# A change to a kernel

A Trainium2 kernel in raw Bass. Each change is traced through the code before it is run; then its result is given, and at the end why.

## The inputs

From the reference program:

~~~python
kernel_name = 'mk_decoder_postln_d1_seqx_r8_9449c5'
~~~

The reference program's inputs, by name, type and shape:

~~~text
x: float32 [32, 64, 128]
ctx_1024: float32 [32, 64, 128]
mask_BxS2_bf1: bool [32, 64]
L0_attn_beta: float32 [16]
L0_attn_Wq: float32 [128, 128]
L0_attn_bq: float32 [128]
L0_attn_Wk: float32 [128, 128]
L0_attn_bk: float32 [128]
L0_attn_Wv: float32 [128, 128]
L0_attn_bv: float32 [128]
L0_attn_Wo: float32 [128, 128]
L0_attn_bo: float32 [128]
L0_xattn_W_q: float32 [128, 128]
L0_xattn_W_kv: float32 [128, 256]
L0_xattn_W_c: float32 [128, 128]
L0_ffn_w_gate: float32 [128, 8]
L0_ffn_c_fc: float32 [8, 128, 384]
L0_ffn_c_proj: float32 [8, 192, 128]
~~~

## The kernel

This version passes the check below. Parts that the changes do not touch are left out, as marked.

~~~python
from contextlib import ExitStack
import numpy as np
import concourse.bass as bass
from concourse import mybir
ALU = mybir.AluOpType
ACT = mybir.ActivationFunctionType
AX = mybir.AxisListType
F32 = mybir.dt.float32
BF16 = mybir.dt.bfloat16
U32 = mybir.dt.uint32
U8 = mybir.dt.uint8
S, B, C = 32, 64, 128
N = S * B
H, D = 16, 8
T = 128
NT = N // T
CT = 4
CH = CT * T
NC = N // CH
# ... lines 20 to 27 left out
UW = UT * T
E, K2, CAP = 8, 2, 512
F = 192
FR = F - 128
ROW = C + 2
EPS = 1e-5
# ... lines 34 to 42 stand in the diff
HEAD_MAJOR = (8 * (P_ // 64) + P_ % 8) * D + (P_ % 64) // 8
def constants():
    k = np.zeros((128, K_COLS), np.float32)
    k[:, K_ID:K_ID + 128] = np.eye(128)
    k[:, K_TRI:K_TRI + 128] = np.triu(np.ones((128, 128)), 1)
    s = np.arange(S)
    k[:, K_CAUSAL:K_CAUSAL + S] = (s[None, :] >= (np.arange(128) % S)[:, None])
    w = (1.0 / np.float32(10000.0) ** (np.arange(1, D + 1, 2, dtype=np.float32) / np.float32(D))).astype(np.float32)
    d = HEAD_MAJOR % D
    angle = np.arange(1, B + 1, dtype=np.float32)[None, :] * w[d // 2][:, None]
    sign = np.where(d % 2 == 0, -1.0, 1.0)[:, None]
    scale = 1.0 / np.sqrt(np.float64(D))
    k[:, K_COSQ:K_COSQ + B] = np.cos(angle) * scale
    k[:, K_SINQ:K_SINQ + B] = np.sin(angle) * sign * scale
# ... lines 57 to 63 stand in the diff
        part = bits.view(np.float32)[0]
        for p in (r, 64 + r):
            k[p, K_COEF:K_COEF + 3] = (1.0, part, -part)
        rest -= np.float64(part)
    assert rest == 0
    k[:, K_COEF + 3] = EPS
    k[:, K_SLOT:K_SLOT + J] = (P_[:, None] % 8 == np.arange(J)[None, :])
    k[:, K_NEG:K_NEG + H] = -1.0 * (P_[:, None] % H == np.arange(H)[None, :])
    dest = (np.arange(NT)[None, :, None] * T + np.arange(T)[:, None, None] + N * np.arange(K2)[None, None, :])
    blank = np.zeros((128, ROW), np.float32)
    blank.view(np.uint32)[:, C] = int(UNUSED)
    return k, dest.astype(np.uint32).reshape(128, NT * K2), blank
def decoder_layer(nc, xT_d, ctxT_d, mask_d, maskT_d, cols_d, w1_d, w2_d, wg_d, fc_d, proj_d, const_d, dest_d, blank_d, out):
    with ExitStack() as ctx:
        def sb(name, shape, dt=F32):
            return ctx.enter_context(nc.sbuf_tensor(name, shape, dt))
        def sem(name):
            return ctx.enter_context(nc.semaphore(name))
        slots_d = nc.dram_tensor("slots_d", (E * CAP, ROW), F32, kind="Internal").ap()
        picks_d = nc.dram_tensor("picks_d", (K2 * N, C), F32, kind="Internal").ap()
# ... lines 84 to 88 left out
        wg = sb("wg", [128, E])
        fc = sb("fc", [128, E, 2 * F])
        pj0 = sb("pj0", [128, E, C])
        pj1 = sb("pj1", [128, E, C])
        cst = sb("cst", [128, K_COLS])
# ... lines 94 to 96 left out
        dest = sb("dest", [128, NT, K2], U32)
        blank = sb("blank", [128, ROW])
        tri = sb("tri", [128, 128], BF16)
        ones = sb("ones", [128, 128], BF16)
# ... lines 101 to 113 left out
        x2T = sb("x2T", [128, CH])
# ... lines 115 to 117 left out
        stats = sb("stats", [128, 3 * NT, 6])
        mv = sb("mv", [128, 3 * NT, 2])
# ... lines 120 to 140 left out
        xrow = early[:, 0:NT * K2 * ROW].rearrange("p (t k n) -> p t k n", t=NT, k=K2)
# ... lines 142 to 148 left out
        ys = [wflat[:, YB + e * CT * C:YB + (e + 1) * CT * C].rearrange("p (j n) -> p j n", j=CT) for e in range(YS)]
        xeT = [ra[:, 0, :], ra[:, 1, :]]
        sil = [soft[:, 2 * i:2 * i + 2, :] for i in range(2)]
        hid = [work[:, 2 * i:2 * i + 2, :] for i in range(2)]
        vflat = VB[:, :, :, :, :].rearrange("p a x g v -> p (a x g v)")
        Y = [vflat[:, k * NT * C:(k + 1) * NT * C].rearrange("p (t c) -> p t c", c=C) for k in range(2)]
        Z = vflat[:, 2 * NT * C:3 * NT * C].rearrange("p (t c) -> p t c", c=C)
        R = vflat[:, 3 * NT * C:4 * NT * C].rearrange("p (t c) -> p t c", c=C)
        gl = sb("gl", [128, CT, E])
# ... lines 158 to 171 stand in the diff
        PB = ctx.enter_context(nc.psum_tensor("PB", [128, 2, 512], F32))
        P4, P5, P6, P7 = (ctx.enter_context(nc.psum_tensor(f"P{i}", [128, 512], F32))[:, :] for i in (4, 5, 6, 7))
        PS2 = [PA, PB]
        ld_x = [sem(f"ld_x{c}") for c in range(NC)]
        ld_wqk, ld_wvo, ld_cst, ld_cols = sem("ld_wqk"), sem("ld_wvo"), sem("ld_cst"), sem("ld_cols")
        ld_ctx, ld_w2, ld_mask, ld_mcol, ld_dest, ld_blank = (
            sem(n) for n in ("ld_ctx", "ld_w2", "ld_mask", "ld_mcol", "ld_dest", "ld_blank"))
        ld_wg, ld_fc, ld_pj, init_d = sem("ld_wg"), sem("ld_fc"), sem("ld_pj"), sem("init_d")
        z_wide = [sem(f"z_wide{i}") for i in range(2)]
        z_vb = [sem(f"z_vb{i}") for i in range(2)]
        z_pj, vn_ones, ones_ready = sem("z_pj"), sem("vn_ones"), sem("ones_ready")
        pe_bias, bias_ready, sc_ready, xb_ready = sem("pe_bias"), sem("bias_ready"), sem("sc_ready"), sem("xb_ready")
        rows_ready, mcol_ready = sem("rows_ready"), sem("mcol_ready")
        act_chain, dve_chain, pool_chain = sem("act_chain"), sem("dve_chain"), sem("pool_chain")
        widened_pool = sem("widened_pool")
        widened = [sem(f"widened{i}") for i in range(2)]
        pe_qk, pe_v, pe_s1, pe_pv1, pe_out1, pe_t1 = (sem(n) for n in ("pe_qk", "pe_v", "pe_s1", "pe_pv1", "pe_out1", "pe_t1"))
        sp_abs, sp_lin, sp_exp, sp_ln, sp_w, sp_done = (sem(n) for n in ("sp_abs", "sp_lin", "sp_exp", "sp_ln", "sp_w", "sp_done"))
        v_copied = sem("v_copied")
        vb1_in = [sem(f"vb1_in{i}") for i in range(2)]
        vb2_in = [sem(f"vb2_in{i}") for i in range(2)]
        p1_ready, rden1, o_norm1, o_ready1 = sem("p1_ready"), sem("rden1"), sem("o_norm1"), sem("o_ready1")
        mv1, r01, shift1, norm1, x1T_ready = sem("mv1"), sem("r01"), sem("shift1"), sem("norm1"), sem("x1T_ready")
        pe_k, k_evac, k_done, pe_q, q_evac, q_done, pe_q0, q0_mul, q0_done = (
            sem(n) for n in ("pe_k", "k_evac", "k_done", "pe_q", "q_evac", "q_done", "pe_q0", "q0_mul", "q0_done"))
        pe_s2, max_ready, pe_sub, exp_done, pt_ready, pe_pv2 = (
# ... lines 198 to 205 stand in the diff
            sem(n) for n in ("pe_te", "xeT_ready", "pe_h", "sil_ready", "hid_ready", "pe_y", "ys_ready"))
        picked = [sem(f"picked{e}") for e in range(E)]
        y_in = [sem(f"y_in{c}") for c in range(NC)]
        mv3, r03, shift3, norm3, last_half = sem("mv3"), sem("r03"), sem("shift3"), sem("norm3"), sem("last_half")
        y_sum, stored = sem("y_sum"), sem("stored")
        def col(a, b=None):
            return cst[:, a:(a + 1 if b is None else b)]
        ident = cst[:, K_ID:K_ID + 128]
# ... lines 214 to 223 stand in the diff
        def table(key_col):
            return cst[:, None, key_col:key_col + B].to_broadcast([128, CH // B, B])
        def by_s(ap):
# ... lines 227 to 238 stand in the diff
                                            bounds_check=E * CAP - 1, oob_is_err=False).then_inc(scattered, 16)
        def expert_psum(e):
            if e % 2:
                return PB[:, 0, :], PB[:, 1, :], P5[:, :]
            return PA[:, 0, :], PA[:, 1, :], P6[:, :]
        block = ctx.enter_context(nc.Block())
        @block.sync
        def _(sp):
# ... lines 247 to 252 left out
            def widen(w):
# ... lines 254 to 260 left out
                elif w < NC + 2:
# ... lines 262 to 266 left out
            def place1(c):
                sp.wait_ge(v_copied, c + 1)
# ... lines 269 to 276 left out
            def place2(c):
                b = (c + 1) % 2
                sp.wait_ge(v_copied, NC + c + 1)
# ... lines 280 to 306 left out
            sp.wait_ge(scattered, 16 * NT * K2)
            for e in range(E):
                sp.dma_start(et[e][:, :, :], slots_d[e * CAP:(e + 1) * CAP, :].rearrange("(p j) n -> p j n", j=CT)).then_inc(et_in[e], 16)
            for e in range(E):
                sp.wait_ge(picked[e], 16 * CT)
            for c in range(NC):
                for k in range(K2):
                    sp.dma_start(Y[k][:, c * CT:(c + 1) * CT, :],
                                 picks_d[k * N + c * CH:k * N + (c + 1) * CH, :].rearrange("(t p) n -> p t n", p=T)).then_inc(y_in[c], 16)
# ... lines 316 to 325 left out
        def _(pool):
            chain = [0]
            def link(ins):
                chain[0] += 1
                ins.then_inc(pool_chain, 1)
                pool.wait_ge(pool_chain, chain[0])
            def softplus_rest(c, r):
# ... lines 333 to 336 left out
                pool.tensor_tensor(wbuf[n], ebuf[n], wbuf[n], ALU.add).then_inc(sp_w, 1)
            def rope_sum(s, cos, sin, dst):
                pool.tensor_tensor(by_s(ra[:, s, :]), by_s(ra[:, s, :]), table(cos), ALU.mult)
                link(pool.tensor_tensor(by_s(rb[:, s, :]), by_s(rb[:, s, :]), table(sin), ALU.mult))
                return pool.tensor_tensor(dst, ra[:, s, :], rb[:, s, :], ALU.add)
# ... lines 342 to 346 left out
            def rope_q(c):
                pool.wait_ge(q_evac, 2 * c)
# ... lines 349 to 363 left out
            pool.tensor_scalar(nrow[:, :], mask8, col(K_COEF + 2), col(K_COEF + 1), ALU.mult, ALU.add).then_inc(rows_ready, 1)
            pool.wait_ge(ld_mcol, 16)
            pool.tensor_scalar(mcol[:, :], mcol8[:, :], 1.0, 0.0, ALU.mult, ALU.add).then_inc(mcol_ready, 1)
            for c in range(NC):
                rope_k(c)
            rope_q(1)
            rope_q(2)
            for b in range(2):
# ... lines 372 to 379 stand in the diff
                    pool.indirect_dma_start(out=picks_d, out_offset=bass.IndirectOffsetOnAxis(ap=et[e][:, j, C:C + 1].bitcast(U32), axis=0),
                                            in_=ys[e % YS][:, j, :], in_offset=None,
                                            bounds_check=K2 * N - 1, oob_is_err=False).then_inc(picked[e], 16)
            for c in range(NC):
                pool.wait_ge(y_in[c], 32)
                pool.tensor_tensor(Z[:, c * CT:(c + 1) * CT, :], Y[0][:, c * CT:(c + 1) * CT, :], Y[1][:, c * CT:(c + 1) * CT, :], ALU.add).then_inc(y_sum, 1)
        @block.scalar
        def _(act):
            chain = [0]
            def link(ins):
                chain[0] += 1
                ins.then_inc(act_chain, 1)
                act.wait_ge(act_chain, chain[0])
            act.dma_start(cols[:, :], cols_d).then_inc(ld_cols, 16)
            act.dma_start(cst[:, :], const_d).then_inc(ld_cst, 16)
            act.preload_act_table_set("natural_log_exp_and_others")
            act.wait_ge(ld_cols, 16)
            link(act.activation(scol[:, 3:4], cols[:, 0:1], ACT.Exp, scale=-1.0))
            link(act.mul(scol[:, 0:1], scol[:, 3:4], float(D) ** -0.5))
# ... lines 399 to 401 left out
            def softplus(c, r):
# ... lines 403 to 407 left out
                act.activation(xlin[n], QK_BANK[n], ACT.Identity, scale=scol[:, 0:1], bias=scol[:, 1 + r:2 + r]).then_inc(sp_lin, 1)
                if n == 0:
                    act.wait_ge(pe_bias, 1)
                    act.activation(obias[:, :], PB[:, 1, 0:1], ACT.Identity, bias=cols[:, 3:4]).then_inc(bias_ready, 1)
                act.wait_ge(sp_abs, n + 1)
                act.activation(ebuf[n], ebuf[n], ACT.Exp, scale=-1.0).then_inc(sp_exp, 1)
                act.wait_ge(sp_exp, n + 1)
                act.activation(lbuf[n], ebuf[n], ACT.Ln, bias=1.0).then_inc(sp_ln, 1)
            def v_copy(n, bank):
# ... lines 417 to 423 left out
                act.copy(vn[:, n % 2, :, :, 0:D], bank[:, :].rearrange("p (i h d) -> p i h d", i=CT, h=H)).then_inc(v_copied, 1)
            def norm1_start(u):
# ... lines 426 to 429 left out
                act.activation(r0[:, a:b], lnv[:, a:b], ACT.Exp, scale=-0.5).then_inc(r01, 1)
# ... lines 431 to 439 left out
            def x1T_copy(u):
# ... lines 441 to 445 left out
                act.copy(dst, P6[:, 0:UW].rearrange("p (b s) -> p b s", s=S)).then_inc(x1T_ready, 1)
            def k_copy(c, half):
# ... lines 448 to 452 left out
                act.copy((ra, rb)[half][:, c % 2, :], (P6 if c == 0 else P7)[:, :]).then_inc(k_evac, 1)
            def q_copy(c, half):
# ... lines 455 to 459 left out
                act.copy((ra, rb)[half][:, (c + 1) % 2, :], P6[:, :]).then_inc(q_evac, 1)
# ... lines 461 to 464 left out
            act.dma_start(mask8, mask_d.to_broadcast([128, N])).then_inc(ld_mask, 16)
# ... lines 466 to 473 left out
            act.dma_start(dest[:, :, :], dest_d.rearrange("p (t k) -> p t k", k=K2)).then_inc(ld_dest, 16)
            for k in range(2, NU + 5):
# ... lines 476 to 496 left out
                if k == 5:
                    act.wait_ge(ld_blank, 16)
                    act.dma_start(slots_d.rearrange("(p j) n -> p j n", p=128),
                                  blank[:, None, :].to_broadcast([128, E * CAP // 128, ROW])).then_inc(init_d, 16)
                if k == 6:
                    act.dma_start(picks_d.rearrange("(p j) n -> p j n", p=128),
                                  blank[:, None, 0:C].to_broadcast([128, K2 * N // 128, C])).then_inc(init_d, 16)
            def exp2(t):
                act.wait_ge(pe_sub, t + 1)
                if t == 0:
                    act.wait_ge(mcol_ready, 1)
                if t >= 2:
# ... lines 509 to 536 stand in the diff
                for c in due(k, 1):
                    if c + 1 < NC:
                        q_copy(c + 1, 1)
                for c in due(k, 3):
                    if c < 2:
# ... lines 542 to 553 stand in the diff
                    act.dma_start(wg[:, :], wg_d).then_inc(ld_wg, 16)
                if k == 8:
                    for b in range(2):
                        act.wait_ge(widened[b], widened_count(NC + b))
                    act.dma_start(pj1[64:128, :, :], proj_d[:, 128:F, :].rearrange("e p n -> p e n")).then_inc(ld_pj, 16)
# ... lines 559 to 562 left out
            def xeT_copy(e):
# ... lines 564 to 566 left out
                act.copy(xeT[e % 2], P4[:, :]).then_inc(xeT_ready, 1)
# ... lines 568 to 574 left out
            def weigh(e):
# ... lines 576 to 578 left out
                for j in range(CT):
                    act.activation(ys[e % YS][:, j, :], P7[:, j * C:(j + 1) * C], ACT.Copy,
                                   scale=et[e][:, j, C + 1:C + 2]).then_inc(ys_ready, 1)
# ... lines 582 to 591 left out
            for c in range(NC + 1):
                if c < NC:
# ... lines 594 to 596 left out
                    act.activation(r0[:, a:b], lnv[:, a:b], ACT.Exp, scale=-0.5).then_inc(r03, 1)
# ... lines 598 to 603 left out
        def _(pe):
            def project_qk(n):
# ... lines 606 to 611 left out
                if n == 7:
                    pe.wait_ge(v_copied, 2)
# ... lines 614 to 684 left out
            def project_k(c, half):
# ... lines 686 to 689 left out
                elif c == 1 and half == 0:
                    pe.wait_ge(v_copied, NC)
                else:
                    pe.wait_ge(k_evac, 2 * c + half)
                pe.matmul((P6 if c == 0 else P7)[:, :], w2[:, 2 + half, :], ctxT[:, c * CH:(c + 1) * CH], start=True, stop=True).then_inc(pe_k, 1)
# ... lines 695 to 702 left out
            pe.wait_ge(v_copied, 1)
            project_v(1, P7)
            project_qk(6)
            for k in range(NU + 4):
# ... lines 707 to 722 left out
                if k == 4:
                    pe.wait_ge(v_copied, 3)
# ... lines 725 to 730 left out
                if k == NU + 1:
                    pe.wait_ge(v_copied, NC + 1)
# ... lines 733 to 735 left out
            def project_q0(hf):
# ... lines 737 to 739 left out
                else:
                    pe.wait_ge(v_copied, NC + 2)
                for half in range(2):
                    bank = ((P4, P5), (P6, P7))[hf][half]
                    pe.matmul(bank[:, 0:CH // 2], w2[:, half, :], x1T[:, hf * CH // 2:(hf + 1) * CH // 2],
                              start=True, stop=True).then_inc(pe_q0, 1)
            def project_q(c, half):
                if half:
                    pe.wait_ge(q_evac, 2 * c - 1)
                elif c == 1:
                    pe.wait_ge(q0_done, 2)
# ... lines 751 to 775 stand in the diff
                if t >= 2:
                    pe.wait_ge(exp_done, t - 1)
                for r in range(R2):
                    for q in range(2):
                        a = t * T + q * B
                        pe.matmul(PS2[t % 2][64 * q:64 * q + 64, r, :], ones[64 * r:64 * r + 64, 0:64],
                                  nrow[64 * r:64 * r + 64, None, a:a + B].to_broadcast([64, J, B]), start=True, stop=False)
                if t in (0, 2):
                    pe.wait_ge(q0_done, 1 + t // 2)
                elif i == 0:
# ... lines 786 to 788 left out
                for r in range(R2):
                    for q in range(2):
                        a = i * T + q * B
# ... lines 792 to 795 left out
            def subtract(t):
                pe.wait_ge(max_ready, t + 1)
                for r in range(R2):
                    for a in range(G):
                        ps = slice(32 * a, 32 * a + 32)
                        ins = pe.matmul(PS2[t % 2][ps, r, :], mT[ps, t % 2, :],
                                        negE[ps, r * J:(r + 1) * J, None].to_broadcast([32, J, B]), start=False, stop=True,
                                        skip_group_check=True)
                ins.then_inc(pe_sub, 1)
            def values2(t):
# ... lines 806 to 811 left out
                else:
                    pe.wait_ge(q0_done, 2)
                for i in range(I):
                    for k in range(2):
                        for g in range(G):
                            h = I * g + i
# ... lines 818 to 857 stand in the diff
            project_q0(1)
            for k in range(NT + 8):
                if k < NT:
                    scores2(k)
# ... lines 862 to 877 stand in the diff
                    if c + 1 < NC:
                        project_q(c + 1, 1)
                for c in due(k, 2):
                    if c < 2:
                        pe.wait_ge(q_evac, 2 * (c + 1))
                        project_v(NC + 2 + c, P6)
            def turn_rows(e):
# ... lines 885 to 887 left out
                for j in range(CT):
                    ins = pe.transpose(P4[:, j * T:(j + 1) * T], et[e][:, j, 0:C], ident)
# ... lines 890 to 902 left out
            def expert_out(e):
# ... lines 904 to 908 left out
                for j in range(CT):
                    o = P7[:, j * C:(j + 1) * C]
                    pe.matmul(o, hid[e % 2][:, 0, j * T:(j + 1) * T], pj0[:, e, :], start=True, stop=False)
                    ins = pe.matmul(o, hid[e % 2][:, 1, j * T:(j + 1) * T], pj1[:, e, :], start=False, stop=True)
# ... lines 913 to 923 left out
        def _(dve):
            chain = [0]
            def link(ins):
                chain[0] += 1
                ins.then_inc(dve_chain, 1)
                dve.wait_ge(dve_chain, chain[0])
# ... lines 930 to 932 left out
            def softplus(c, r):
# ... lines 934 to 948 left out
                dve.tensor_tensor((qs, ks)[r][c % 2], xlin[n], wbuf[n], ALU.add).then_inc(sp_done, 1)
            def causal(u):
# ... lines 951 to 955 left out
                dve.tensor_tensor(P1[u % 2][:, :, :, :, :].rearrange("p r i j s -> p (r i j) s"),
                                  PA[:, :, :].rearrange("p r (a s) -> p (r a) s", s=S),
                                  cst[:, None, K_CAUSAL:K_CAUSAL + S].to_broadcast([128, R2 * UT * J, S]), ALU.mult).then_inc(p1_ready, 1)
            def tail1(u):
                pv = PB[:, u % 2, 0:UT * I * G * V9].rearrange("p (a g v) -> p a g v", g=G, v=V9)
                dve.wait_ge(pe_pv1, u + 1)
                dve.reciprocal(rden[:, u % 2, :, :], pv[:, :, :, D]).then_inc(rden1, 1)
# ... lines 963 to 971 left out
            def moments1(u):
# ... lines 973 to 976 left out
                for i in range(UT):
                    dve.bn_aggr(mv[:, UT * u + i, :], stats[:, UT * u + i, :]).then_inc(mv1, 1)
            def newton(a, b):
                link(dve.tensor_tensor(r1[:, a:b], r0[:, a:b], r0[:, a:b], ALU.mult))
                link(dve.scalar_tensor_tensor(r1[:, a:b], mv[:, a:b, 1], EPS, r1[:, a:b], ALU.add, ALU.mult))
                link(dve.tensor_scalar(r1[:, a:b], r1[:, a:b], -0.5, 1.5, ALU.mult, ALU.add))
                link(dve.tensor_tensor(rstd[:, a:b], r1[:, a:b], r0[:, a:b], ALU.mult))
                return dve.scalar_tensor_tensor(shift[:, a:b], mv[:, a:b, 0], -1.0, rstd[:, a:b], ALU.mult, ALU.mult)
            def newton1(u):
                dve.wait_ge(r01, u + 1)
                newton(UT * u, UT * (u + 1)).then_inc(shift1, 1)
            def residual1(c):
                dve.wait_ge(bias_ready, 1)
                dve.wait_ge(ld_x[c], 16)
                dve.tensor_scalar(xb[:, c * CH:(c + 1) * CH], xT[:, c * CH:(c + 1) * CH], obias[:, 0:1], None, ALU.add).then_inc(xb_ready, 1)
# ... lines 992 to 998 left out
            for k in range(NU + 3):
# ... lines 1000 to 1010 left out
                    softplus(3, 0)
                if k == 4:
                    softplus(3, 1)
                if 3 <= k <= NU + 2:
                    newton1(k - 3)
# ... lines 1016 to 1026 stand in the diff
            for hf in range(2):
                ba, bb = ((P4, P5), (P6, P7))[hf]
                w = CH // 2
                cos, sin = (cst[:, None, a:a + B].to_broadcast([128, w // B, B]) for a in (K_COSQ, K_SINQ))
                ta, tb = soft[:, 0, hf * w:(hf + 1) * w], soft[:, 1, hf * w:(hf + 1) * w]
                dve.wait_ge(pe_q0, 2 * hf + 1)
                dve.tensor_tensor(by_s(ta), by_s(ba[:, 0:w]), cos, ALU.mult).then_inc(q0_mul, 1)
                dve.wait_ge(pe_q0, 2 * hf + 2)
                dve.tensor_tensor(by_s(tb), by_s(bb[:, 0:w]), sin, ALU.mult).then_inc(q0_mul, 1)
                dve.wait_ge(q0_mul, 2 * hf + 2)
                dve.tensor_tensor(qT2[:, 0, hf * w:(hf + 1) * w], ta, tb, ALU.add).then_inc(q0_done, 1)
            dve.wait_ge(q0_done, 2)
            pv = pv2.rearrange("p (i g v) -> p i g v", i=I, g=G)
            def weight_sums(t):
                dve.wait_ge(pe_pv2, t + 1)
                dve.reciprocal(rden[:, t % 2, 0:I, :], pv[:, :, :, D]).then_inc(rden2, 1)
            def divide(t):
                dve.wait_ge(rden2, t + 1)
                dve.tensor_tensor(O[:, t % 2, 0, :, :, :].rearrange("p g i d -> p i g d"), pv[:, :, :, 0:D],
                                  rden[:, t % 2, 0:I, :, None].to_broadcast([128, I, G, D]), ALU.mult).then_inc(o_norm2, 1)
# ... lines 1047 to 1063 stand in the diff
                b = t % 2
                dve.wait_ge(pe_s2, t + 1)
                link(dve.tensor_reduce(mx2[:, b, :], scores_of(t), AX.X, ALU.max))
                link(dve.tensor_copy(mparts[:, b, 0:H], mx2[:, b, :]))
                link(dve.tensor_tensor(mparts[:, b, H:2 * H], mx2[:, b, :], mparts[:, b, 0:H], ALU.subtract))
                if t >= 2:
                    dve.wait_ge(pe_sub, t - 1)
                dve.transpose(mT[:, b, :], mparts[:, b, :]).then_inc(max_ready, 1)
            def turn_probs(t):
                dve.wait_ge(exp_done, t + 1)
# ... lines 1074 to 1114 stand in the diff
                if 1 <= k <= NT:
                    turn_probs(k - 1)
                if 2 <= k <= NT + 1:
# ... lines 1118 to 1134 stand in the diff
            for e in range(E):
                pa, pg, pm = expert_psum(e)
                dve.wait_ge(sil_ready, e + 1)
                if e >= 2:
                    dve.wait_ge(pe_y, e - 1)
                dve.tensor_tensor(hid[e % 2][:, 0, :], sil[e % 2][:, 0, :], pg, ALU.mult)
                dve.tensor_tensor(hid[e % 2][64:128, 1, :], sil[e % 2][64:128, 1, :], pm[64:128, :], ALU.mult).then_inc(hid_ready, 1)
            for c in range(NC + 1):
                if c < NC:
                    dve.wait_ge(y_sum, c + 1)
                    a, b = c * CT, (c + 1) * CT
                    link(dve.tensor_tensor(Z[:, a:b, :], Z[:, a:b, :], xrow[:, a:b, 0, 0:C], ALU.add))
                    for t in range(a, b):
                        ins = dve.bn_stats(stats[:, 2 * NT + t, :], Z[:, t, :])
                    link(ins)
                    for t in range(a, b):
                        dve.bn_aggr(mv[:, 2 * NT + t, :], stats[:, 2 * NT + t, :]).then_inc(mv3, 1)
                if c:
                    dve.wait_ge(r03, c)
                    newton(2 * NT + (c - 1) * CT, 2 * NT + c * CT).then_inc(shift3, 1)
            dve.wait_ge(shift3, NC)
            for t in range(NT - CT // 2, NT):
                dve.tensor_scalar(R[:, t, :], Z[:, t, :], mv[:, 2 * NT + t, 0:1], rstd[:, 2 * NT + t:2 * NT + t + 1],
                                  ALU.subtract, ALU.mult).then_inc(last_half, 1)
def _lay_out(i):
    f = lambda n: np.asarray(i[n])
    p, swap = HEAD_MAJOR, HEAD_MAJOR ^ 1
    wq, wkv = f("L0_xattn_W_q"), f("L0_xattn_W_kv")
    wk, wv = wkv[:, :C], wkv[:, C:]
    fc = f("L0_ffn_c_fc")
    fc = np.concatenate([fc[:, :, 0:128], fc[:, :, F:F + 128], fc[:, :, 128:F], fc[:, :, F + 128:]], axis=2)
    k, dest, blank = constants()
    mask = np.ascontiguousarray(f("mask_BxS2_bf1")).view(np.uint8).reshape(N)
# ... lines 1168 to 1194 left out
~~~

## The check

Each version is built for the chip and then run in the instruction-level simulator with its race detector on. The run must end, and the outputs must be finite and agree with the reference within bounds. A version can fail by a data race, a semaphore race, a deadlock, NaN or inf, wrong values, a read of memory that it has not written, or a refusal by the build. The simulator fills memory that was never written with NaN and refuses most reads of bytes that still belong to an earlier tile.

## Change 1, to the kernel above

~~~diff
--- before.py
+++ after.py
@@ -34,9 +34,11 @@
 SP_SLOTS, POOL_SLOTS = range(0, 4), range(4, J)
 YS = 6
 UNUSED = 1e6
+GROUPS = [(0, 4), (4, 4), (8, 4), (12, 2), (14, 2)]
+NG = len(GROUPS)
 K_ID, K_TRI, K_CAUSAL = 0, 128, 256
 K_COSQ, K_SINQ, K_COSK, K_SINK = 288, 352, 416, 480
-K_RANK, K_BASE, K_COEF, K_SLOT = 544, 552, 560, 564
+K_RANK, K_BASE, K_LIM, K_COEF, K_SLOT = 544, 552, 560, 568, 572
 K_NEG = K_SLOT + J
 K_COLS = K_NEG + H
 P_ = np.arange(C)
@@ -57,7 +59,8 @@
     k[:, K_COSK:K_COSK + B] = np.cos(angle)
     k[:, K_SINK:K_SINK + B] = np.sin(angle) * sign
     k[:, K_RANK:K_RANK + E] = E - np.arange(E)
-    k[:, K_BASE:K_BASE + E] = CAP * np.arange(E)
+    k[0, K_BASE:K_BASE + E] = CAP * np.arange(E)
+    k[:, K_LIM:K_LIM + E] = CAP * (np.arange(E) + 1)
     rest = np.float64(-1e9)
     for r in range(3):
         bits = np.array([rest], np.float32).view(np.uint32) & np.uint32(0xFFFF0000)
@@ -158,14 +161,14 @@
         ge = sb("ge", [128, CT, E])
         gs = sb("gs", [128, CT, E])
         g1 = sb("g1", [128, CT])
-        gm = sb("gm", [128, K2, CT])
+        gm = sb("gm", [128, CT])
         gt = sb("gt", [128, CT, E])
         pick = sb("pick", [128, K2, CT, E])
-        mem = sb("mem", [128, CT + 1, E], BF16)
-        carry = [sb(f"carry{i}", [128, E]) for i in range(2)]
+        mem = sb("mem", [128, CT, E], BF16)
+        taken = sb("taken", [128, NG, E], BF16)
+        base = sb("base", [128, E], BF16)
         pos = sb("pos", [128, CT, E])
         pp = sb("pp", [128, K2, CT, E])
-        psel = sb("psel", [128, K2, CT])
         over = sb("over", [128, CT, E])
         slot = sb("slot", [128, NT, K2], U32)
         PA = ctx.enter_context(nc.psum_tensor("PA", [128, 2, 512], F32))
@@ -198,8 +201,8 @@
             sem(n) for n in ("pe_s2", "max_ready", "pe_sub", "exp_done", "pt_ready", "pe_pv2"))
         rden2, o_norm2, o_ready2, pe_out2, mv2, r02, shift2, norm2 = (
             sem(n) for n in ("rden2", "o_norm2", "o_ready2", "pe_out2", "mv2", "r02", "shift2", "norm2"))
-        pe_t2, x2T_ready, pe_gate, gate_sub, gate_exp, mem_ready, pe_cum, slot_ready = (
-            sem(n) for n in ("pe_t2", "x2T_ready", "pe_gate", "gate_sub", "gate_exp", "mem_ready", "pe_cum", "slot_ready"))
+        pe_t2, x2T_ready, pe_gate, gate_sub, gate_exp, mem_ready, taken_ready, pe_cum, slot_ready = (
+            sem(n) for n in ("pe_t2", "x2T_ready", "pe_gate", "gate_sub", "gate_exp", "mem_ready", "taken_ready", "pe_cum", "slot_ready"))
         scattered = sem("scattered")
         et_in = [sem(f"et_in{e}") for e in range(E)]
         pe_te, xeT_ready, pe_h, sil_ready, hid_ready, pe_y, ys_ready = (
@@ -214,10 +217,15 @@
         QK_BANK = [P4, P5, P6, PB[:, 0, :], P4, P5, P6, P7]
         def out1(u):
             return (P4, P5)[u % 2]
-        def out2(i):
-            return P4[:, i * T:(i + 1) * T]
-        gate_psum = P5[:, (CT + 1) * E:(2 * CT + 1) * E]
-        cum_psum = P5[:, 0:(CT + 1) * E]
+        def bank2(m):
+            return P6 if m == NG - 2 else P4
+        def gate_psum(m):
+            n = GROUPS[m][1]
+            return (P6 if m == NG - 1 else P5)[:, CT * E:(CT + n) * E].rearrange("p (t e) -> p t e", e=E)
+        def cum_psum(m):
+            return P5[:, 0:GROUPS[m][1] * E].rearrange("p (t e) -> p t e", e=E)
+        def behind(k, off):
+            return [m for m, (t0, n) in enumerate(GROUPS) if k == t0 + n - 1 + off]
         pv2 = P7[:, 0:I * G * V9]
         def due(k, off):
             return [(k - off) // CT] if k >= off and (k - off) % CT == 0 and (k - off) // CT < NC else []
@@ -227,12 +235,13 @@
             return ap.rearrange("p (s b) -> p s b", b=B)
         def widened_count(w):
             return 16 * (J * (w // 2 + 1) - (len(POOL_SLOTS) if w % 2 == 0 else 0))
-        def scatter(pool, c):
-            if c == 0:
+        def scatter(pool, m):
+            t0, n = GROUPS[m]
+            if m == 0:
                 pool.wait_ge(init_d, 32)
-            pool.wait_ge(slot_ready, c + 1)
-            pool.wait_ge(norm2, CT * (c + 1))
-            for t in range(c * CT, (c + 1) * CT):
+            pool.wait_ge(slot_ready, m + 1)
+            pool.wait_ge(norm2, t0 + n)
+            for t in range(t0, t0 + n):
                 for k in range(K2):
                     pool.indirect_dma_start(out=slots_d, out_offset=bass.IndirectOffsetOnAxis(ap=slot[:, t, k:k + 1], axis=0),
                                             in_=xrow[:, t, k, :], in_offset=None,
@@ -372,8 +381,8 @@
                 pool.wait_ge(widened[b], widened_count(NC + b))
             pool.memset(pj1[0:64, :, :], 0.0).then_inc(z_pj, 1)
             rope_q(3)
-            for c in range(NC):
-                scatter(pool, c)
+            for m in range(NG):
+                scatter(pool, m)
             for e in range(E):
                 for j in range(CT):
                     pool.wait_ge(ys_ready, CT * e + j + 1)
@@ -509,28 +518,32 @@
                     act.wait_ge(pt_ready, t - 1)
                 act.activation(SC[t % 2][:, :, :], PS2[t % 2][:, :, :].rearrange("p a (h b) -> p (a h) b", b=B), ACT.Exp,
                                scale=mcol[:, t:t + 1]).then_inc(exp_done, 1)
-            def norm2_start(c):
-                a, b = NT + c * CT, NT + (c + 1) * CT
-                act.wait_ge(mv2, CT * (c + 1))
+            def norm2_start(m):
+                t0, n = GROUPS[m]
+                a, b = NT + t0, NT + t0 + n
+                act.wait_ge(mv2, t0 + n)
                 link(act.activation(lnv[:, a:b], mv[:, a:b, 1], ACT.Ln, bias=col(K_COEF + 3)))
                 act.activation(r0[:, a:b], lnv[:, a:b], ACT.Exp, scale=-0.5).then_inc(r02, 1)
-            def apply2(c):
-                act.wait_ge(shift2, c + 1)
-                for i in range(CT):
-                    t = NT + c * CT + i
-                    act.activation(xrow[:, c * CT + i, :, 0:C], out2(i)[:, None, :].to_broadcast([128, K2, C]), ACT.Identity,
+            def apply2(m):
+                t0, n = GROUPS[m]
+                act.wait_ge(shift2, m + 1)
+                for i in range(n):
+                    t = NT + t0 + i
+                    act.activation(xrow[:, t0 + i, :, 0:C], bank2(m)[:, None, i * T:(i + 1) * T].to_broadcast([128, K2, C]), ACT.Identity,
                                    scale=rstd[:, t:t + 1], bias=shift[:, t:t + 1]).then_inc(norm2, 1)
-            def x2T_copy(c):
-                act.wait_ge(pe_t2, c + 1)
-                if c:
-                    act.wait_ge(pe_gate, c)
-                act.copy(x2T[:, :], P4[:, :]).then_inc(x2T_ready, 1)
-            def gate_exp_step(c):
-                act.wait_ge(gate_sub, c + 1)
-                act.activation(ge[:, :, :], gl[:, :, :], ACT.Exp).then_inc(gate_exp, 1)
-            for k in range(NT + 7):
-                for c in due(k, 7):
-                    norm2_start(c)
+            def x2T_copy(m):
+                n = GROUPS[m][1]
+                act.wait_ge(pe_t2, m + 1)
+                if m:
+                    act.wait_ge(pe_gate, m)
+                act.copy(x2T[:, 0:n * T], bank2(m)[:, 0:n * T]).then_inc(x2T_ready, 1)
+            def gate_exp_step(m):
+                n = GROUPS[m][1]
+                act.wait_ge(gate_sub, m + 1)
+                act.activation(ge[:, 0:n, :], gl[:, 0:n, :], ACT.Exp).then_inc(gate_exp, 1)
+            for k in range(NT + 6):
+                for m in behind(k, 4):
+                    norm2_start(m)
                 for c in due(k, 0):
                     if c + 1 < NC:
                         q_copy(c + 1, 0)
@@ -542,12 +555,12 @@
                         v_copy(NC + 2 + c, P6)
                 if k < NT:
                     exp2(k)
-                for c in due(k, 7):
-                    apply2(c)
-                for c in due(k, 8):
-                    x2T_copy(c)
-                for c in due(k, 9):
-                    gate_exp_step(c)
+                for m in behind(k, 4):
+                    apply2(m)
+                for m in behind(k, 5):
+                    x2T_copy(m)
+                for m in behind(k, 6):
+                    gate_exp_step(m)
                 if k == 1:
                     act.wait_ge(sp_done, 2 * NC)
                     act.dma_start(fc[:, :, :], fc_d.rearrange("p (e f) -> p e f", e=E)).then_inc(ld_fc, 16)
@@ -751,25 +764,12 @@
                 else:
                     pe.wait_ge(v_copied, NC + c + 1)
                 pe.matmul(P6[:, :], w2[:, half, :], x1T[:, c * CH:(c + 1) * CH], start=True, stop=True).then_inc(pe_q, 1)
-            issued = {"out": 0, "turn": 0, "gate": 0, "count": 0}
-            def bank4_free():
-                pe.wait_ge(q0_done, 1)
-                if issued["out"]:
-                    pe.wait_ge(norm2, CT * issued["out"])
-                if issued["turn"]:
-                    pe.wait_ge(x2T_ready, issued["turn"])
-            def bank5_free():
-                pe.wait_ge(q0_done, 1)
-                if issued["gate"]:
-                    pe.wait_ge(gate_sub, issued["gate"])
-                if issued["count"]:
-                    pe.wait_ge(slot_ready, issued["count"])
             def scores2(t):
                 c, i = divmod(t, CT)
                 b = c % 2
                 if t == 0:
                     pe.wait_ge(rows_ready, 1)
-                    pe.wait_ge(ones_ready, 3)
+                    pe.wait_ge(ones_ready, 4)
                     pe.wait_ge(p1_ready, NU)
                 if t == 1:
                     pe.wait_ge(o_norm1, NU)
@@ -818,40 +818,56 @@
                             ins = pe.matmul(pv2[32 * g:32 * g + 32, i * G * V9:(i + 1) * G * V9], PT[t % 2][:, h, k, :],
                                             VB[:, b, 2 * i2 + k, :, h * V9:(h + 1) * V9], start=(k == 0), stop=(k == 1))
                 ins.then_inc(pe_pv2, 1)
-            def project_out2(c):
-                pe.wait_ge(o_ready2, CT * (c + 1))
-                bank4_free()
-                issued["out"] += 1
-                for t in range(c * CT, (c + 1) * CT):
-                    o = out2(t % CT)
+            def project_out2(m):
+                t0, n = GROUPS[m]
+                pe.wait_ge(o_ready2, t0 + n)
+                if m == 0:
+                    pe.wait_ge(q0_done, 1)
+                elif m == NG - 2:
+                    pe.wait_ge(q_evac, 2 * (NC - 1))
+                    pe.wait_ge(v_copied, 2 * NC)
+                elif m == NG - 1:
+                    pe.wait_ge(x2T_ready, NG - 2)
+                else:
+                    pe.wait_ge(x2T_ready, m)
+                for i in range(n):
+                    t = t0 + i
+                    o = bank2(m)[:, i * T:(i + 1) * T]
                     pe.matmul(o, OT[:, (t // 2) % 4, (t % 2) * T:(t % 2 + 1) * T], w2[:, 5, :], start=True, stop=False)
                     ins = pe.matmul(o, x1T[:, t * T:(t + 1) * T], ident, start=False, stop=True)
-                ins.then_inc(pe_out2, 1)
-            def turn2(c):
-                bank4_free()
-                issued["turn"] += 1
-                for i in range(CT):
-                    t = c * CT + i
-                    pe.wait_ge(norm2, t + 1)
-                    ins = pe.transpose(P4[:, i * T:(i + 1) * T], xrow[:, t, 0, 0:C], ident)
+                ins.then_inc(pe_out2, n)
+            def turn2(m):
+                t0, n = GROUPS[m]
+                pe.wait_ge(norm2, t0 + n)
+                for i in range(n):
+                    ins = pe.transpose(bank2(m)[:, i * T:(i + 1) * T], xrow[:, t0 + i, 0, 0:C], ident)
                 ins.then_inc(pe_t2, 1)
-            def gate(c):
-                if c == 0:
+            def gate(m):
+                if m == 0:
                     pe.wait_ge(ld_wg, 16)
-                bank5_free()
-                issued["gate"] += 1
-                pe.wait_ge(x2T_ready, c + 1)
-                for i in range(CT):
-                    ins = pe.matmul(gate_psum[:, i * E:(i + 1) * E], x2T[:, i * T:(i + 1) * T], wg[:, :], start=True, stop=True)
+                    pe.wait_ge(q0_done, 1)
+                elif m == NG - 1:
+                    pe.wait_ge(x2T_ready, NG - 1)
+                else:
+                    pe.wait_ge(slot_ready, m)
+                pe.wait_ge(x2T_ready, m + 1)
+                for i in range(GROUPS[m][1]):
+                    ins = pe.matmul(gate_psum(m)[:, i, :], x2T[:, i * T:(i + 1) * T], wg[:, :], start=True, stop=True)
                 ins.then_inc(pe_gate, 1)
-            def count(c):
-                pe.wait_ge(mem_ready, c + 1)
-                bank5_free()
-                issued["count"] += 1
-                pe.matmul(cum_psum, tri[:, :], mem[:, :, :].rearrange("p t e -> p (t e)"), start=True, stop=True)
-                for j in range(CT):
-                    m = CT - j
-                    ins = pe.matmul(cum_psum[:, (j + 1) * E:], ones[:, :], mem[:, j:j + 1, :].to_broadcast([128, m, E]),
+            def count(m):
+                n = GROUPS[m][1]
+                o = cum_psum(m)
+                pe.wait_ge(mem_ready, m + 1)
+                pe.wait_ge(gate_sub, min(m + 1, NG - 1))
+                if m:
+                    pe.wait_ge(taken_ready, m)
+                    pe.wait_ge(slot_ready, m)
+                pe.matmul(o, tri[:, :], mem[:, 0:n, :], start=True, stop=True)
+                pe.matmul(o, ones[:, :], base[:, None, :].to_broadcast([128, n, E]), start=False, stop=True, skip_group_check=True)
+                for q in range(m):
+                    pe.matmul(o, ones[:, :], taken[:, q:q + 1, :].to_broadcast([128, n, E]), start=False, stop=True, skip_group_check=True)
+                for j in range(n - 1):
+                    ins = pe.matmul(o[:, j + 1:n, :], ones[:, :], mem[:, j:j + 1, :].to_broadcast([128, n - 1 - j, E]),
                                     start=False, stop=True, skip_group_check=True)
                 ins.then_inc(pe_cum, 1)
             project_q0(0)
@@ -862,16 +878,16 @@
                 for c in due(k, 0):
                     if c + 1 < NC:
                         project_q(c + 1, 0)
-                for c in due(k, 6):
-                    project_out2(c)
+                for m in behind(k, 3):
+                    project_out2(m)
                 if 2 <= k <= NT + 1:
                     values2(k - 2)
-                for c in due(k, 8):
-                    turn2(c)
-                for c in due(k, 9):
-                    gate(c)
-                for c in due(k, 11):
-                    count(c)
+                for m in behind(k, 5):
+                    turn2(m)
+                for m in behind(k, 6):
+                    gate(m)
+                for m in behind(k, 8):
+                    count(m)
                 if k < NT:
                     subtract(k)
                 for c in due(k, 1):
@@ -1016,11 +1032,10 @@
                 if 2 <= k <= NU + 1:
                     moments1(k - 2)
                 if k == 5:
-                    dve.memset(carry[0][:, :], 0.0)
-                    dve.memset(mem[:, :, :], 0.0)
                     dve.memset(ones[:, :], 1.0).then_inc(ones_ready, 1)
                     dve.tensor_copy(tri[:, :], cst[:, K_TRI:K_TRI + 128]).then_inc(ones_ready, 1)
                     dve.tensor_copy(negE[:, :], cst[:, K_NEG:K_NEG + H]).then_inc(ones_ready, 1)
+                    dve.tensor_copy(base[:, :], cst[:, K_BASE:K_BASE + E]).then_inc(ones_ready, 1)
             dve.wait_ge(ld_dest, 16)
             dve.tensor_copy(xrow[:, :, :, C].bitcast(U32), dest[:, :, :])
             dve.wait_ge(rows_ready, 1)
@@ -1047,17 +1062,17 @@
             def turn_out(t):
                 dve.wait_ge(o_norm2, t + 1)
                 if t >= 2 * CT:
-                    dve.wait_ge(pe_out2, t // CT - 1)
+                    dve.wait_ge(pe_out2, t - 2 * CT + 1)
                 dve.transpose(OT[:, (t // 2) % 4, (t % 2) * T:(t % 2 + 1) * T],
                               O[:, t % 2, 0, :, :, :].rearrange("p g i d -> p (g i d)")).then_inc(o_ready2, 1)
-            def moments2(c):
-                dve.wait_ge(pe_out2, c + 1)
-                for i in range(CT):
-                    ins = dve.bn_stats(stats[:, NT + c * CT + i, :], out2(i))
+            def moments2(m):
+                t0, n = GROUPS[m]
+                dve.wait_ge(pe_out2, t0 + n)
+                for i in range(n):
+                    ins = dve.bn_stats(stats[:, NT + t0 + i, :], bank2(m)[:, i * T:(i + 1) * T])
                 link(ins)
-                for i in range(CT):
-                    t = NT + c * CT + i
-                    dve.bn_aggr(mv[:, t, :], stats[:, t, :]).then_inc(mv2, 1)
+                for i in range(n):
+                    dve.bn_aggr(mv[:, NT + t0 + i, :], stats[:, NT + t0 + i, :]).then_inc(mv2, 1)
             def scores_of(t):
                 return PS2[t % 2][:, :, :].rearrange("p a (h b) -> p (a h) b", b=B)
             def maxima(t):
@@ -1074,41 +1089,48 @@
                 if t >= 2:
                     dve.wait_ge(pe_pv2, t - 1)
                 dve.transpose(PT[t % 2][:, :, :, :].rearrange("p h k s -> p (h k s)"), SC[t % 2][:, :, :].rearrange("p h b -> p (h b)")).then_inc(pt_ready, 1)
-            def route_a(c):
-                dve.wait_ge(pe_gate, c + 1)
-                p = gate_psum.rearrange("p (t e) -> p t e", e=E)
-                link(dve.tensor_reduce(g1[:, :], p, AX.X, ALU.max))
-                dve.tensor_tensor(gl[:, :, :], p, g1[:, :, None].to_broadcast([128, CT, E]), ALU.subtract).then_inc(gate_sub, 1)
-            def route_b(c):
-                dve.wait_ge(gate_exp, c + 1)
-                link(dve.tensor_reduce(g1[:, :], ge[:, :, :], AX.X, ALU.add))
-                link(dve.reciprocal(g1[:, :], g1[:, :]))
-                link(dve.tensor_tensor(gs[:, :, :], ge[:, :, :], g1[:, :, None].to_broadcast([128, CT, E]), ALU.mult))
-                rank = cst[:, None, K_RANK:K_RANK + E].to_broadcast([128, CT, E])
-                for k in range(K2):
-                    link(dve.tensor_reduce(gm[:, k, :], gs[:, :, :], AX.X, ALU.max))
-                    link(dve.tensor_tensor(gt[:, :, :], gs[:, :, :], gm[:, k, :, None].to_broadcast([128, CT, E]), ALU.is_equal))
-                    link(dve.tensor_tensor(gt[:, :, :], gt[:, :, :], rank, ALU.mult))
-                    link(dve.tensor_reduce(g1[:, :], gt[:, :, :], AX.X, ALU.max))
-                    link(dve.tensor_tensor(pick[:, k, :, :], rank, g1[:, :, None].to_broadcast([128, CT, E]), ALU.is_equal))
-                    if k == 0:
-                        link(dve.scalar_tensor_tensor(gs[:, :, :], pick[:, 0, :, :], -2.0, gs[:, :, :], ALU.mult, ALU.add))
-                if c:
-                    dve.wait_ge(pe_cum, c)
-                dve.tensor_tensor(mem[:, 0:CT, :], pick[:, 0, :, :], pick[:, 1, :, :], ALU.add).then_inc(mem_ready, 1)
-                dve.tensor_copy(xrow[:, c * CT:(c + 1) * CT, :, C + 1].rearrange("p t k -> p k t"), gm[:, :, :])
-            def route_c(c):
-                dve.wait_ge(pe_cum, c + 1)
-                cum = cum_psum.rearrange("p (t e) -> p t e", e=E)
-                base = cst[:, None, K_BASE:K_BASE + E].to_broadcast([128, CT, E])
-                link(dve.tensor_tensor(pos[:, :, :], cum[:, 0:CT, :], carry[c % 2][:, None, :].to_broadcast([128, CT, E]), ALU.add))
-                link(dve.tensor_scalar(over[:, :, :], pos[:, :, :], float(CAP), UNUSED, ALU.is_ge, ALU.mult))
-                dve.tensor_tensor(carry[(c + 1) % 2][:, :], cum[:, CT, :], carry[c % 2][:, :], ALU.add)
-                link(dve.tensor_tensor(pos[:, :, :], pos[:, :, :], base, ALU.add))
-                link(dve.tensor_tensor(pos[:, :, :], pos[:, :, :], over[:, :, :], ALU.add))
-                link(dve.tensor_tensor(pp[:, :, :, :], pos[:, None, :, :].to_broadcast([128, K2, CT, E]), pick[:, :, :, :], ALU.mult))
-                link(dve.tensor_reduce(psel[:, :, :], pp[:, :, :, :], AX.X, ALU.add))
-                dve.tensor_copy(slot[:, c * CT:(c + 1) * CT, :].rearrange("p t k -> p k t"), psel[:, :, :]).then_inc(slot_ready, 1)
+            def over_e(ap, n):
+                return ap[:, 0:n, None].to_broadcast([128, n, E])
+            def const_e(a, n):
+                return cst[:, None, a:a + E].to_broadcast([128, n, E])
+            def route_a(m):
+                n = GROUPS[m][1]
+                p = gate_psum(m)
+                dve.wait_ge(pe_gate, m + 1)
+                link(dve.tensor_reduce(g1[:, 0:n], p, AX.X, ALU.max))
+                dve.tensor_tensor(gl[:, 0:n, :], p, over_e(g1, n), ALU.subtract).then_inc(gate_sub, 1)
+                dve.wait_ge(gate_sub, m + 1)
+                link(dve.scalar_tensor_tensor(gt[:, 0:n, :], gl[:, 0:n, :], 0.0, const_e(K_RANK, n), ALU.is_ge, ALU.mult))
+                link(dve.tensor_reduce(g1[:, 0:n], gt[:, 0:n, :], AX.X, ALU.max))
+                link(dve.tensor_tensor(pick[:, 0, 0:n, :], const_e(K_RANK, n), over_e(g1, n), ALU.is_equal))
+            def route_b(m):
+                t0, n = GROUPS[m]
+                dve.wait_ge(gate_exp, m + 1)
+                link(dve.scalar_tensor_tensor(gs[:, 0:n, :], pick[:, 0, 0:n, :], -2.0, ge[:, 0:n, :], ALU.mult, ALU.add))
+                link(dve.tensor_reduce(gm[:, 0:n], gs[:, 0:n, :], AX.X, ALU.max))
+                link(dve.tensor_tensor(gt[:, 0:n, :], gs[:, 0:n, :], over_e(gm, n), ALU.is_equal))
+                link(dve.tensor_tensor(gt[:, 0:n, :], gt[:, 0:n, :], const_e(K_RANK, n), ALU.mult))
+                link(dve.tensor_reduce(g1[:, 0:n], gt[:, 0:n, :], AX.X, ALU.max))
+                link(dve.tensor_tensor(pick[:, 1, 0:n, :], const_e(K_RANK, n), over_e(g1, n), ALU.is_equal))
+                if m:
+                    dve.wait_ge(pe_cum, m)
+                dve.tensor_tensor(mem[:, 0:n, :], pick[:, 0, 0:n, :], pick[:, 1, 0:n, :], ALU.add).then_inc(mem_ready, 1)
+                link(dve.tensor_reduce(g1[:, 0:n], ge[:, 0:n, :], AX.X, ALU.add))
+                w = xrow[:, t0:t0 + n, :, C + 1]
+                link(dve.reciprocal(w[:, :, 0], g1[:, 0:n]))
+                dve.tensor_tensor(w[:, :, 1], w[:, :, 0], gm[:, 0:n], ALU.mult)
+                if m < NG - 1:
+                    dve.wait_ge(mem_ready, m + 1)
+                    with nc.allow_low_precision("small whole numbers"):
+                        dve.tensor_reduce(taken[:, m, :], mem[:, 0:n, :].rearrange("p t e -> p e t"), AX.X, ALU.add).then_inc(taken_ready, 1)
+            def route_c(m):
+                t0, n = GROUPS[m]
+                cum = cum_psum(m)
+                dve.wait_ge(pe_cum, m + 1)
+                link(dve.tensor_tensor(over[:, 0:n, :], cum, const_e(K_LIM, n), ALU.is_ge))
+                link(dve.scalar_tensor_tensor(pos[:, 0:n, :], over[:, 0:n, :], UNUSED, cum, ALU.mult, ALU.add))
+                link(dve.tensor_tensor(pp[:, :, 0:n, :], pos[:, None, 0:n, :].to_broadcast([128, K2, n, E]), pick[:, :, 0:n, :], ALU.mult))
+                dve.tensor_reduce(slot[:, t0:t0 + n, :].rearrange("p t k -> p k t"), pp[:, :, 0:n, :], AX.X, ALU.add).then_inc(slot_ready, 1)
             for k in range(NT + 8):
                 if k < NT:
                     maxima(k)
@@ -1118,17 +1140,17 @@
                     weight_sums(k - 2)
                     divide(k - 2)
                     turn_out(k - 2)
-                for c in due(k, 11):
-                    route_c(c)
-                for c in due(k, 7):
-                    dve.wait_ge(r02, c + 1)
-                    newton(NT + c * CT, NT + (c + 1) * CT).then_inc(shift2, 1)
-                for c in due(k, 9):
-                    route_a(c)
-                for c in due(k, 10):
-                    route_b(c)
-                for c in due(k, 6):
-                    moments2(c)
+                for m in behind(k, 3):
+                    moments2(m)
+                for m in behind(k, 4):
+                    dve.wait_ge(r02, m + 1)
+                    newton(NT + GROUPS[m][0], NT + sum(GROUPS[m])).then_inc(shift2, 1)
+                for m in behind(k, 8):
+                    route_c(m)
+                for m in behind(k, 6):
+                    route_a(m)
+                for m in behind(k, 7):
+                    route_b(m)
             dve.wait_ge(pe_pv2, NT)
             for i in range(2):
                 link(dve.memset(hid[i][0:64, 1, :], 0.0))
~~~

### Trace

1. Hunks, in order.
- Constants: GROUPS (five groups: 4, 4, 4, 2, 2 tiles), NG = 5; column K_LIM added, K_COEF and K_SLOT moved by 8; K_BASE now filled in row 0 only.
- Buffers: gm shrinks, mem loses a tile, carry and psel go, taken [128, NG, E] and base [128, E] in bf16 arrive.
- Semaphores: taken_ready added.
- PSUM views: bank2(m) is P4, or P6 for m = 3; gate_psum(m) is P5, or P6 for m = 4; cum_psum(m) is in P5; behind(k, off) added.
- Pool: scatter per group.
- ACT: norm2_start, apply2, x2T_copy and gate_exp_step per group; loop of NT + 6 trips.
- PE: bank4_free and bank5_free removed; project_out2, turn2, gate and count rewritten; schedule by behind.
- DVE: base copied at k == 5; moments2 and route_a/b/c rewritten; turn_out's wait on pe_out2 rescaled; schedule by behind.

2. Constants and base. `k[0, K_BASE:K_BASE + E] = CAP * np.arange(E)` leaves rows 1 to 127 zero, so a ones matmul over base gives 512e in every partition. Multiples of 512 up to 3584 (7 × 512) are exact in bf16. base is written at DVE k == 5 with the fourth ones_ready increment, and PE takes `pe.wait_ge(ones_ready, 4)` in scores2(0), before any count. The read is covered.

3. Trip numbers. The group ends t0+n-1 are 3, 7, 11, 13, 15, with NT = 16.
- project_out2 and moments2 (off 3): k = 6, 10, 14, 16, 18.
- newton, norm2_start and apply2 (off 4): 7, 11, 15, 17, 19.
- turn2 and x2T_copy (off 5): 8, 12, 16, 18, 20.
- gate, route_a and gate_exp_step (off 6): 9, 13, 17, 19, 21.
- route_b (off 7): 10, 14, 18, 20, 22.
- count and route_c (off 8): 11, 15, 19, 21, 23.
The PE and DVE loops have 24 trips and ACT has 22, so every group gets its steps.

4. Does bank P4 lose a wait with bank4_free gone? project_out2(1) at k = 10 takes `pe.wait_ge(x2T_ready, m)` = 1. x2T_copy(0) is the last P4 reader of group 0. The moments2 reads come before shift2 and hence before norm2, on which turn2 waits. Group 2 is alike with x2T_ready 2. Group 4 returns to P4 with x2T_ready NG - 2 = 3, which covers group 2. Each reuse is ordered.

5. Is P6 free for group 3? It waits q_evac 6 and v_copied 8. q_copy runs both halves for c + 1 = 1, 2, 3, giving 6. The v copies with indices up to NC + 3 bring v_copied to 8. Both values are reached by ACT trip 9, before PE trip 16. That pair is enough for P6.

6. turn_out and pe_out2. The increment is now n on the last matmul, so the values are 4, 8, 12, 14, 16. At t = 8 the wait is 1, met by group 0's 4; at t = 12 it is 5, met by 8; at t = 15 it is 8. OT has a ring of eight tiles, and tile t - 8 is consumed by then. The Trainium skill speaks of compute semaphores stepping by 1; whether a larger step is refused is not shown, so nothing rests on it.

7. bank5_free is replaced by explicit waits, so the cycles need checking. gate(m) for middle m takes:
`pe.wait_ge(slot_ready, m)`
The only printed increment of slot_ready is at the end of route_c, one per group. route_c(m) begins with `dve.wait_ge(pe_cum, m + 1)`, and pe_cum is raised by count(m) on PE.
- gate(1), k = 13: needs slot_ready 1, from route_c(0), from count(0) issued at PE k = 11. Met.
- gate(2), k = 17: needs slot_ready 2, from route_c(1), from count(1) issued at k = 15. Met.
- gate(3), k = 19: needs slot_ready 3, from route_c(2), which needs pe_cum 3, from count(2). count(2) is also at k = 19.

8. Which comes first in PE trip 19? The loop reads:
`for m in behind(k, 6): gate(m)` and then `for m in behind(k, 8): count(m)`.
So gate(3) stands in front of count(2) in the PE stream. The short group 3 ends two tiles after group 2, exactly the difference between offsets 6 and 8. Can the sequencer step over the wait? The wait belongs to PE's own stream. The Trainium skill's TensorE page allows only LDWEIGHTS to be pulled ahead, while MATMULs stay in program order; count(2) therefore does not issue until gate(3)'s wait is met.

9. Could another path raise slot_ready to 3? route_c(0) and route_c(1) give 2. DVE trip 19 runs newton(4) and then route_c(2), in the printed order newton, route_c, route_a. To follow newton(4): it needs r02 = 5, from ACT norm2_start(4) at k = 19, which needs mv2 = 16 from moments2(4) at DVE k = 18, which needs pe_out2 = 16 from PE k = 18. These can all be reached: turn2(3) at PE k = 18 needs norm2 14, and x2T_copy(3) needs pe_gate 3 from gate(2). DVE therefore arrives at `dve.wait_ge(pe_cum, 3)` and stops. ACT then stops in gate_exp_step(3), waiting for gate_sub 4. PE stops at slot_ready 3. The circle is gate(3) → route_c(2) → count(2) → gate(3), and no timing breaks it.

10. Does anything disturb groups 0 to 2 before that? In P5 the gate columns start at 32 and the count columns are 0 to 31, in one bank. count(m) waits gate_sub m + 1, so route_a's reads are done before PE writes the bank; gate(1) and gate(2) wait for route_c's reads through slot_ready. In x2T, the copy waits pe_gate m before overwriting. mem is overwritten only after pe_cum m. taken(m) is written before taken_ready, on which count(m + 1) waits. No earlier race appears.

11. Remaining places. `link` or a wait stands between each DVE write and its reader in route_a and route_b: gl is covered by the gate_sub wait, and mem by the mem_ready wait before taken is reduced. The bf16 reduction sits under allow_low_precision. The reduction from fp32 into the U32 slot is not under it; whether the builder minds an integer output is not shown, and no verdict is drawn. pick[:, 0] is rewritten by route_a(3) after route_c(2) in the same queue and trip, and the `link` wait behind route_c(2)'s read of pick keeps that order. Totals of SBUF shift by well under a kilobyte per partition.

12. Ranking. The wait circle at PE trip 19 is certain on every schedule and needs no particular timing. A refusal over the U32 reduction or the step-n increment is only possible. The run is expected to stall with PE on slot_ready 3, DVE on pe_cum 3 and ACT on gate_sub 4, and the scatters for groups 2 to 4 never start.

Verdict before the run: it deadlocks (chance of passing: 3 in 100).

### Result

The version was refused by the build.

~~~text
ValueError: Not accumulating in float32! This might be a precision bug. Fix or silence `with nc.allow_low_precision(reason=...):`
  line 1214, in kernel: decoder_layer(nc, *args, out)
  line 939, in decoder_layer: @block.vector
  line 1149, in _: route_c(m)
  line 1133, in route_c: dve.tensor_reduce(slot[:, t0:t0 + n, :].rearrange("p t k -> p k t"), pp[:, :, 0:n, :], AX.X, ALU.add).then_inc(slot_ready, 1)
~~~

## Trying a fix

The build refuses the `dve.tensor_reduce(slot[...], ..., ALU.add)` that route_c(m) ends with: "Not accumulating in float32!". `slot` is declared `U32`, so the add's output is not fp32. The old code reduced into the fp32 `psel` and converted with `tensor_copy`; the change merged both and dropped `psel`. Step 11 left this open. The repair needs an fp32 sum, a linked wait, then the conversion carrying slot_ready. The other narrow add, into the bf16 `taken`, has its own permission in the change.

Behind the refusal stands the circle of steps 7 to 9. In PE trip 19, 13 + 6 = 11 + 8, gate(3) waits for slot_ready 3, which needs count(2), printed after it. The wait protects P5, so it must stay; count must be issued before gate.

~~~diff
--- before.py
+++ after.py
@@ -170,4 +170,5 @@
         pos = sb("pos", [128, CT, E])
         pp = sb("pp", [128, K2, CT, E])
+        psel = sb("psel", [128, K2, CT])
         over = sb("over", [128, CT, E])
         slot = sb("slot", [128, NT, K2], U32)
@@ -885,8 +886,8 @@
                 for m in behind(k, 5):
                     turn2(m)
+                for m in behind(k, 8):
+                    count(m)
                 for m in behind(k, 6):
                     gate(m)
-                for m in behind(k, 8):
-                    count(m)
                 if k < NT:
                     subtract(k)
@@ -1131,5 +1132,6 @@
                 link(dve.scalar_tensor_tensor(pos[:, 0:n, :], over[:, 0:n, :], UNUSED, cum, ALU.mult, ALU.add))
                 link(dve.tensor_tensor(pp[:, :, 0:n, :], pos[:, None, 0:n, :].to_broadcast([128, K2, n, E]), pick[:, :, 0:n, :], ALU.mult))
-                dve.tensor_reduce(slot[:, t0:t0 + n, :].rearrange("p t k -> p k t"), pp[:, :, 0:n, :], AX.X, ALU.add).then_inc(slot_ready, 1)
+                link(dve.tensor_reduce(psel[:, :, 0:n], pp[:, :, 0:n, :], AX.X, ALU.add))
+                dve.tensor_copy(slot[:, t0:t0 + n, :].rearrange("p t k -> p k t"), psel[:, :, 0:n]).then_inc(slot_ready, 1)
             for k in range(NT + 8):
                 if k < NT:
~~~

The add now ends in fp32 and slot_ready still rises once per group. In trip 19 count(2) needs mem_ready 3, gate_sub 3, taken_ready 2 and slot_ready 2, all from earlier trips; route_c(2) then frees gate(3). In trip 21 count(3) likewise needs only earlier steps. `psel` adds 32 bytes per partition. The step-n increment of pe_out2, the stepped weight writes and waits in left-out lines remain risks, though a pass is more likely than not. Chance of passing: 77 in 100.

The patched version passed the check.

The run confirms that both edits together pass the simulator's check, its race detector included; the patched version was not run on a chip. The patch cures the refusal and gives up only the fused reduction and conversion. The swap of `count` and `gate` was not tested alone. "The wait protects P5, so it must stay" is too strong: for a `gate(3)` issued ahead of `count(2)`, `slot_ready` 2 covers the reads of P5 in `route_c(1)`, and `x2T_ready` 4, which ACT raises only after its wait for `gate_sub` 3, covers those in `route_a(2)`. With `count(2)` first, as in the patch, `slot_ready` 3 is needed for the reads in `route_c(2)`.

## Why change 1 failed

The builder's rule comes from its own message: an add-reduction has to write float32 or stand under `nc.allow_low_precision`. Before the change the fp32 tile `psel` took the sum and a separate `dve.tensor_copy` made it U32, so the rule was never touched. It is checked while the instruction is being built, whatever the waits and the schedule.

The second rule belongs to the wait circle, which the build never reached: one engine's stream must not wait for a count that depends on its own later instruction. With four tiles in every group, no `gate` and `count` of neighbouring groups fell in one trip, at offsets 9 and 11.

The trace in hindsight. Step 11 went wrong. It reached the deciding line, "The reduction from fp32 into the U32 slot is not under it", and then closed with "no verdict is drawn". The printed code gave stronger warning than that: the neighbouring reduction into bf16 `taken` carries `nc.allow_low_precision`, the removed code reduced into F32 `psel` before a copy to U32, and the check's own list names a refusal by the build as a way to fail. Step 12 then ranked the refusal as "only possible" and put a runtime stall first, although a refusal by the build comes before any execution.

Steps 7 to 9 hold by the code, but no run showed that deadlock: the failing version was never built, and the patched version issues `count` first.

Step 6 left open whether a semaphore increment of n is refused; `ins.then_inc(pe_out2, n)` is untouched in the patched version, which passed.

To carry over. When a change adds or alters an add-reduction, for instance by folding a dtype conversion into it, compare the output tile's declared dtype with float32 and look for `allow_low_precision` around that very call. Rank such a build check ahead of any runtime stall.
